# A change to a kernel

A Trainium2 kernel in raw Bass. Each change is traced through the code before it is run; then its result is given, and at the end why.

## The inputs

From the reference program:

~~~python
kernel_name = 'mk_vit_tower_cls_d1_tok_img1024_r4_01a92c'
~~~

The reference program's inputs, by name, type and shape:

~~~text
x: float32 [16, 96, 96, 3]
cls_tok: float32 [1, 1, 256]
L0_tok_W_proj: float32 [256, 768]
L0_tok_b_proj: float32 [256]
L0_tok_pos_emb: float32 [36, 256]
L0_attn_Wq: float32 [256, 256]
L0_attn_Wk: float32 [256, 256]
L0_attn_Wv: float32 [256, 256]
L0_attn_Wo: float32 [256, 256]
L0_attn_bo: float32 [256]
L0_attn_betas: float32 [1, 4, 1, 1]
L0_attn_mem: float32 [4, 64, 64]
L0_attn_z: float32 [4, 64, 1]
L0_ffn_ln_gamma: float32 [256]
L0_ffn_ln_beta: float32 [256]
L0_ffn_router_w: float32 [8, 256]
L0_ffn_w12: float32 [8, 2048, 256]
L0_ffn_w3: float32 [8, 256, 1024]
~~~

## The kernel

This version passes the check below. Parts that the changes do not touch are left out, as marked.

~~~python
from contextlib import ExitStack
import numpy as np
import concourse.bass as bass
from concourse import mybir
F32 = mybir.dt.float32
F32R = mybir.dt.float32r
BF16 = mybir.dt.bfloat16
U32 = mybir.dt.uint32
ALU = mybir.AluOpType
ACT = mybir.ActivationFunctionType
AX_X = mybir.AxisListType.X
P = 128
D = 256
KD = D // P
IMAGES, SIDE, PATCH, CHANNELS = 16, 96, 16, 3
NPATCH = (SIDE // PATCH) ** 2
S = NPATCH + 1
T = IMAGES * S
KE = PATCH * PATCH * CHANNELS // P
IMG_PER_GROUP = P // S
G_ROWS = IMG_PER_GROUP * S
# ... lines 22 to 28 stand in the diff
CAP = -(-T * TOPK * 5 // (4 * EXPERTS))
NS = CAP
TILE_SLOTS = (P, NS - P)
LANES = (P, 48)
ROW = 288
TOP_AT, TOPI_AT, TOKEN_AT = D, D + 8, D + 16
AREA = 640
# ... lines 36 to 40 left out
MASKED = -3.0e38
def vit_tower(nc, xT, wpT, pos_cls, bias_rows, wqkvoT, bo, betas, mem_diag, z4, gamma, beta, routerT, w12T, w3T,
              c_mask, c_before, c_ident, c_token, c_head, c_expert, c_area, out):
    with ExitStack() as ctx:
        def sb(name, shape, dt=F32):
            return ctx.enter_context(nc.sbuf_tensor(name, shape, dt))
        def sem(name):
            return ctx.enter_context(nc.semaphore(name))
        bank = [ctx.enter_context(nc.psum_tensor(f"bank{i}", [P, 512], F32)) for i in range(8)]
# ... lines 50 to 52 left out
        ident = sb("ident", [P, P])
# ... lines 54 to 73 left out
        def sb1(name, shape, dt=F32):
            return dense.enter_context(nc.sbuf_tensor(name, shape, dt))
        pos = sb1("pos", [G_ROWS, D])
        bias = sb1("bias", [G_ROWS, D])
        ident_bf = sb1("ident_bf", [G_ROWS, G_ROWS], BF16)
        mask_bf = sb1("mask_bf", [G_ROWS, G_ROWS], BF16)
        mask = sb1("mask", [G_ROWS, G_ROWS])
        before = sb1("before", [G_ROWS, G_ROWS])
        x_flat = sb1("x_flat", [P, GROUPS * KE * G_ROWS])
        x_sb = x_flat[:, :].rearrange("p (g k c) -> p g k c", g=GROUPS, k=KE)
        x_taken = [0]
        def in_x_space(rows, a, b, c):
            start = x_taken[0]
            x_taken[0] += a * b * c
            return x_flat[0:rows, start:start + a * b * c].rearrange("p (a b c) -> p a b c", a=a, b=b)
        wp_sb = sb1("wp_sb", [P, KE, D])
        w_sb = sb1("w_sb", [P, 4, KD, D])
        bo_b = sb1("bo_b", [G_ROWS, D])
        area_row = sb1("area_row", [1, EXPERTS])
        token_info = sb1("token_info", [G_ROWS, GROUPS])
# ... lines 94 to 102 stand in the diff
        hn = sb1("hn", [G_ROWS, GROUPS, D])
        TP = GROUPS * G_ROWS
        WP, XG = KE * D, KE * G_ROWS
        wp_hi = sb1("wp_hi", [P, KE, D], F32R)
        wp_lo = sb1("wp_lo", [P, KE, D], F32R)
        x_hi, x_lo = ([sb1(f"x_{n}{b}", [P, KE, G_ROWS], F32R)[:, :, :] for b in range(2)] for n in ("hi", "lo"))
        w_hi = sb1("w_hi", [P, 3, KD, D], F32R)
        w_lo = sb1("w_lo", [P, 3, KD, D], F32R)
        hnT_lo = sb1("hnT_lo", [P, KD, TP], F32R)
        hnT_hi = sb1("hnT_hi", [P, KD, TP], F32R)
        v_sb = sb1("v_sb", [G_ROWS, GROUPS, D])
        qT = sb1("qT", [P, 2, T])
        kT = sb1("kT", [P, 2, T])
# ... lines 116 to 124 stand in the diff
        negmax = sb1("negmax", [G_ROWS, GROUPS, HEADS])
        psums = sb1("psums", [G_ROWS, GROUPS, HEADS])
        aoT = in_x_space(P, 2, 2, G_ROWS)
        xnT = in_x_space(P, 2, KD, G_ROWS)
# ... lines 129 to 141 left out
        yT = sb("yT", [P, KD, NS])
        w_slot = sb("w_slot", [P, EXPERTS, 2])
        slot_token = sb("slot_token", [P, EXPERTS, 2], U32)
        yw = [[sb(f"yw{b}_{s}", [P, D]) for s in range(2)] for b in range(2)]
# ... lines 146 to 152 stand in the diff
        x_lo_done = sem("x_lo_done")
        w_hi_done = sem("w_hi_done")
        w_lo_done = sem("w_lo_done")
        hnT_lo_done = sem("hnT_lo_done")
# ... lines 157 to 159 left out
        in_attn = sem("in_attn")
# ... lines 161 to 163 left out
        h_copied = sem("h_copied")
# ... lines 165 to 172 left out
        qk_in_psum = sem("qk_in_psum")
        q_done = sem("q_done")
        k_done = sem("k_done")
        qneg_done = sem("qneg_done")
        qexp_done = sem("qexp_done")
        sq_done = sem("sq_done")
        gate_exp = sem("gate_exp")
# ... lines 180 to 185 stand in the diff
        gate_in_psum = sem("gate_in_psum")
        memgate_done = sem("memgate_done")
        mem_done = sem("mem_done")
# ... lines 189 to 233 left out
        def cols(g):
            return slice(g * G_ROWS, g * G_ROWS + ROWS[g])
        WIDE = [(m, n) for n in range(2) for m in range(2)]
# ... lines 237 to 243 stand in the diff
        ROUTER_BANKS = (7, 7, 7, 3, 2, 0)
        block = ctx.enter_context(nc.Block())
        @block.sync
        def _(sp):
            for g in range(2):
# ... lines 249 to 260 stand in the diff
            sp.dma_start(z_sb[:, :, :], z4).then_inc(in_attn, 16)
            sp.dma_start(mem_bd[:, :, :], mem_diag).then_inc(in_attn, 16)
            sp.dma_start(head_rows[:, :, :], c_head).then_inc(in_attn, 16)
            sp.dma_start(gamma_t[:, :], gamma).then_inc(in_ffn, 16)
            sp.dma_start(beta_t[:, :], beta).then_inc(in_ffn, 16)
            sp.dma_start(router_sb[:, :, :], routerT).then_inc(in_ffn, 16)
            sp.dma_start(before[:, :], c_before).then_inc(in_ffn, 16)
            sp.dma_start(expert_iota[:, :], c_expert.partition_broadcast(G_ROWS)).then_inc(in_ffn, 16)
            sp.dma_start(expert_of[:, :], c_expert.partition_broadcast(P)).then_inc(in_ffn, 16)
            sp.dma_start(area_row[:, :], c_area).then_inc(in_ffn, 16)
            sp.dma_start(token_info[:, :], c_token).then_inc(in_ffn, 16)
            sp.wait_ge(rows_cleared, 1)
# ... lines 273 to 276 left out
            for b in range(2):
                sp.dma_start(w12[b][:, :], w12T[b]).then_inc(w12_in[b], 16)
                sp.dma_start(w3[b][:, :, :], w3T[b]).then_inc(w3_in[b], 16)
            for g in range(GROUPS):
                sp.wait_ge(h2_done, g + 1)
                sp.dma_start(out[g * G_ROWS:g * G_ROWS + ROWS[g], :], h2[0:ROWS[g], g, :]).then_inc(h2_stored, 16)
# ... lines 283 to 298 left out
        def _(pe):
            E_BANK, T_BANK, V_BANK = (0, 1), (2, 3), (4, 5)
            def embed(g):
# ... lines 302 to 307 left out
                for k in range(KE):
# ... lines 309 to 313 left out
                    mm = pe.matmul(o, x_lo[g % 2][:, k, :], wp_hi[:, k, :], start=False, stop=(k == KE - 1))
                mm.then_inc(embed_done, 1)
            def turn_hn(g):
# ... lines 317 to 322 left out
                for k in range(KD):
                    tr = pe.transpose(bank[T_BANK[g % 2]][:, k * P:k * P + R], hn[0:R, g, k * P:(k + 1) * P], ident[0:R, 0:R])
                tr.then_inc(hnT_in_psum, 1)
            def value(g):
                full = slice(g * G_ROWS, (g + 1) * G_ROWS)
                pe.wait_ge(hnT_done, g + 1)
                pe.wait_ge(hnT_lo_done, g + 1)
                if g == 0:
                    pe.wait_ge(w_hi_done, 1)
                    pe.wait_ge(w_lo_done, 1)
# ... lines 333 to 335 left out
                for k in range(KD):
                    pe.matmul(o, hnT_hi[:, k, full], w_hi[:, 2, k, :], start=(k == 0), stop=False)
                    pe.matmul(o, hnT_hi[:, k, full], w_lo[:, 2, k, :], start=False, stop=False)
                    mm = pe.matmul(o, hnT_lo[:, k, full], w_hi[:, 2, k, :], start=False, stop=(k == KD - 1))
                mm.then_inc(v_in_psum, 1)
            def keep_warm(passes):
                pe.wait_ge(in_wp[0], 16)
                for n in range(passes):
# ... lines 344 to 350 stand in the diff
                    pe.matmul(o, w_hi[:, which, k, rows], hnT_hi[:, k, half(hf)], start=(k == 0), stop=False)
                    pe.matmul(o, w_hi[:, which, k, rows], hnT_lo[:, k, half(hf)], start=False, stop=False)
                    mm = pe.matmul(o, w_lo[:, which, k, rows], hnT_hi[:, k, half(hf)], start=False, stop=(k == KD - 1))
                mm.then_inc(qk_in_psum, 1)
            keep_warm(2)
            for t in range(GROUPS + 3):
                if t < GROUPS:
                    embed(t)
                if t == GROUPS + 1:
                    pe.wait_ge(w_hi_done, 2)
                    pe.wait_ge(w_lo_done, 2)
                    for n in range(2):
# ... lines 363 to 397 stand in the diff
                pe.wait_ge(k_done, 2 if g == 0 else 4)
                if g >= 2:
                    pe.wait_ge(exp_done, g - 1)
                for hh in range(2):
                    pe.matmul(bank[S_BANK[g % 2][hh]][0:R, 0:2 * R].rearrange("p (h c) -> p h c", h=2), ident_bf[:, 0:R],
                              mask_bf[:, 0:R].unsqueeze(1).broadcast_to([G_ROWS, 2, R]), start=True, stop=False, skip_group_check=True)
                for hd in range(HEADS):
                    rows = slice(HD * (hd % 2), HD * (hd % 2) + HD)
                    mm = pe.matmul(bank[S_BANK[g % 2][hd % 2]][0:R, (hd // 2) * R:(hd // 2 + 1) * R], qT[rows, hd // 2, cols(g)],
                                   kT[rows, hd // 2, cols(g)], start=False, stop=True, skip_group_check=True)
                mm.then_inc(s_in_psum, 1)
            def turn_probs(g):
# ... lines 410 to 416 stand in the diff
                    tr = pe.transpose(bank[PT_BANK][0:R, hd * R:(hd + 1) * R], probs[0:R, g % 2, hd, 0:R], ident[0:R, 0:R])
                tr.then_inc(pT_in_psum, 1)
            def attend(g):
                R = ROWS[g]
                pe.wait_ge(pT_done, g + 1)
                if g == 0:
                    pe.wait_ge(memgate_done, 4)
                if g >= 1:
                    pe.wait_ge(ao_done, g)
                for hd in range(HEADS):
                    rows = slice(HD * (hd % 2), HD * (hd % 2) + HD)
                    mm = pe.matmul(bank[PV_BANK][rows, (hd // 2) * R:(hd // 2 + 1) * R],
                                   v_sb[0:R, g, hd * HD:(hd + 1) * HD], probsT[0:R, g % 2, hd, 0:R], start=True, stop=True)
                mm.then_inc(pv_done, 1)
# ... lines 431 to 433 left out
            def project(g):
                R = ROWS[g]
                if g == 0:
                    pe.wait_ge(mem_done, 4)
# ... lines 438 to 443 stand in the diff
                                   start=(k == 0), stop=(k == 1))
                mm.then_inc(wo_done, 1)
            def turn_xn(g):
                R = ROWS[g]
# ... lines 448 to 453 left out
                for k in range(KD):
                    tr = pe.transpose(bank[ROUTER_BANKS[g]][:, k * P:k * P + R], rowbuf[0:R, g, k * P:(k + 1) * P], ident[0:R, 0:R])
                tr.then_inc(xnT_in_psum, 1)
            def route(g):
                R = ROWS[g]
                pe.wait_ge(xnT_done, g + 1)
                for k in range(KD):
                    mm = pe.matmul(bank[ROUTER_BANKS[g]][0:R, 2 * P:2 * P + EXPERTS], xnT[:, g % 2, k, 0:R],
                                   router_sb[:, k, :], start=(k == 0), stop=(k == KD - 1))
                mm.then_inc(logits_in_psum, 1)
            def count(g):
                R = ROWS[g]
                o = bank[ROUTER_BANKS[g]][0:R, 2 * P + EXPERTS:2 * P + 2 * EXPERTS]
                pe.wait_ge(logits_read, g + 1)
                pe.matmul(o, ones_bf[0:1, 0:R], area_bf[:, :], start=True, stop=False)
                for past in range(g):
                    pe.matmul(o, ones_bf[:, 0:R], hot[:, past, :], start=False, stop=False)
# ... lines 471 to 481 stand in the diff
                    order = ((6, route), (3, turn_probs), (4, project), (6, count), (5, turn_xn), (0, score), (3, attend))
                else:
                    order = ((3, turn_probs), (4, project), (3, attend), (6, route), (5, turn_xn), (6, count))
                for lag, stage in order:
                    if 0 <= t - lag < GROUPS and not (stage == score and t - lag < 2):
# ... lines 487 to 492 stand in the diff
                pe.wait_ge(rows_back[e], 48)
                if e >= 1:
                    pe.wait_ge(xb_done, KD * e)
                for k in range(KD):
                    for s, n in enumerate(TILE_SLOTS):
                        tr = pe.transpose(bank[XB_BANK][:, k * D + s * P:k * D + s * P + n], rows_in[0:n, e, s, k * P:(k + 1) * P],
                                          ident[0:n, 0:n])
                tr.then_inc(xT_in_psum, 1)
            def gate_up(e, fc):
# ... lines 502 to 508 left out
                for part in range(2):
                    o = bank[GU_BANK[step % len(GU_BANK)]][:, part * NS:(part + 1) * NS]
                    for k in range(KD):
                        mm = pe.matmul(o, w[:, part, k, :], xb[b][:, k, :], start=(k == 0), stop=(k == KD - 1))
                mm.then_inc(gate_up_in_psum, 1)
            def down(e, fc):
# ... lines 515 to 520 left out
                for k in range(KD):
                    mm = pe.matmul(bank[YT_BANK[k]][:, 0:NS], w3[e % 2][:, fc, k * P:(k + 1) * P], hid[:, step % 4, :],
                                   start=(fc == 0), stop=(fc == FC - 1))
                    if step == STEPS - 1 and k == 0:
                        mm.then_inc(last_half, 1)
                mm.then_inc(down_done, 1)
            def turn_y(e):
# ... lines 528 to 530 left out
                for s, n in enumerate(TILE_SLOTS):
                    for k in range(KD):
                        tr = pe.transpose(bank[Y_BANK][0:n, s * D + k * P:s * D + (k + 1) * P], yT[:, k, s * P:s * P + n], ident[:, :])
                tr.then_inc(y_in_psum, 1)
            def turn_last_y():
# ... lines 536 to 539 left out
                for s, n in enumerate(TILE_SLOTS):
                    for k in range(KD):
                        tr = pe.transpose(bank[(Y_BANK, XB_BANK)[s]][0:n, k * P:(k + 1) * P], yT[:, k, s * P:s * P + n], ident[:, :])
                    tr.then_inc(y_in_psum, 1)
            def keep_busy(passes):
                pe.wait_ge(w12_in[0], 16)
# ... lines 546 to 552 stand in the diff
                    gate_up(e, fc)
                    if fc >= 2:
                        down(e, fc - 2)
                    elif e >= 1:
# ... lines 557 to 565 left out
        def _(act):
            for n, ks in enumerate(WP_HALVES):
                act.dma_start(wp_sb[:, ks, :], wpT[:, ks, :]).then_inc(in_wp[n], 16)
            act.dma_start(ident[:, :], c_ident).then_inc(in_ident, 16)
            def copy_hnT(g):
# ... lines 571 to 574 left out
                act.activation(hnT_hi[:, :, cols(g)], bank[2 + g % 2][:, 0:2 * P].rearrange("p (k c) -> p k c", k=KD)[:, :, 0:R],
                               ACT.Copy).then_inc(hnT_done, 1)
            def copy_v(g):
                R = ROWS[g]
                act.wait_ge(v_in_psum, g + 1)
                act.activation(v_sb[0:R, g, :], bank[4 + g % 2][0:R, 0:D], ACT.Copy).then_inc(v_done, 1)
            def split_x(g):
                act.wait_ge(in_x[g], 16)
                if g >= 2:
                    act.wait_ge(embed_done, g - 1)
                act.activation(x_hi[g % 2], x_sb[:, g, :, :], ACT.Copy).then_inc(x_hi_done, 1)
            def split_wp(n):
# ... lines 587 to 595 stand in the diff
            split_x(1)
            split_w(2)
            for t in range(GROUPS + 3):
                if t + 2 < GROUPS:
# ... lines 600 to 640 stand in the diff
                if t >= 2:
                    act.wait_ge(pT_in_psum, t - 1)
                for hd in range(HEADS):
                    a = act.activation(probs[0:R, t % 2, hd, 0:R], bank[S_BANK[t % 2][hd % 2]][0:R, (hd // 2) * R:(hd // 2 + 1) * R], ACT.Exp,
                                       bias=negmax[0:R, t, hd:hd + 1], accum_out=psums[0:R, t, hd:hd + 1])
                a.then_inc(exp_done, 1)
            def copy_probsT(g):
# ... lines 648 to 651 left out
                act.activation(probsT[0:R, g % 2, :, 0:R], bank[PT_BANK][0:R, 0:HEADS * R].rearrange("p (h c) -> p h c", h=HEADS),
                               ACT.Copy).then_inc(pT_done, 1)
            def copy_xnT(g):
# ... lines 655 to 660 left out
                for k in range(KD):
                    a = act.activation(xnT[:, g % 2, k, 0:R], bank[ROUTER_BANKS[g]][:, k * P:k * P + R], ACT.Identity,
                                       scale=gamma_t[:, k:k + 1], bias=beta_t[:, k:k + 1])
                a.then_inc(xnT_done, 1)
            def copy_gate(n):
# ... lines 666 to 682 stand in the diff
                for k in range(KD):
                    act.activation(xb[e % 2][:, k, :], bank[XB_BANK][:, k * D:k * D + NS], ACT.Identity,
                                   scale=gamma_t[:, k:k + 1], bias=beta_t[:, k:k + 1]).then_inc(xb_done, 1)
            def weigh():
                act.wait_ge(gap_done, 1)
                act.activation(e1[:, :, :], gap[:, :, :], ACT.Exp).then_inc(e1_done, 1)
# ... lines 689 to 694 left out
            def take_yT(e):
# ... lines 696 to 698 left out
                for k in range(KD):
                    act.activation(yT[:, k, :], bank[YT_BANK[k]][:, 0:NS], ACT.Copy).then_inc(yT_done, 1)
            def outputs(e):
                b = e % 2
                act.wait_ge(y_in_psum, e + 1)
                for s, n in enumerate(TILE_SLOTS):
# ... lines 705 to 709 left out
                    act.activation(yw[b][s][0:n, :], bank[Y_BANK][0:n, s * D:(s + 1) * D], ACT.Copy,
                                   scale=w_slot[0:n, e, s:s + 1]).then_inc(yw_done[s], 1)
# ... lines 712 to 727 left out
            act.activation(yT[:, 0, :], bank[YT_BANK[0]][:, 0:NS], ACT.Copy).then_inc(yT_done, 1)
            act.wait_ge(y_in_psum, e + 1)
            act.wait_ge(scattered[e % 2][0], 16 * (e // 2))
            act.activation(yw[e % 2][0][0:P, :], bank[Y_BANK][0:P, 0:D], ACT.Copy, scale=w_slot[0:P, e, 0:1]).then_inc(yw_done[0], 1)
        @block.vector
        def _(dve):
            steps = [0]
            def then(ins):
                steps[0] += 1
                ins.then_inc(dve_step, 1)
# ... lines 738 to 744 stand in the diff
            dve.memset(hnT_lo[:, :, T:TP].bitcast(F32), 0.0)
            dve.memset(hnT_hi[:, :, T:TP].bitcast(F32), 0.0).then_inc(hnT_pad, 1)
            dve.memset(rows_in[:, :, :, :], 0.0).then_inc(rows_cleared, 1)
            def norm1(g):
                R = ROWS[g]
                dve.wait_ge(rstd1_done, g + 1)
                dve.tensor_scalar(hn[0:R, g, :], h[0:R, g, :], mv1[0:R, g, 0:1], rstd1[0:R, g:g + 1],
                                  ALU.subtract, ALU.mult).then_inc(hn_done, 1)
            def split_x(g):
                dve.wait_ge(x_hi_done, g + 1)
                dve.tensor_tensor(x_lo[g % 2], x_sb[:, g, :, :], x_hi[g % 2].bitcast(F32), ALU.subtract).then_inc(x_lo_done, 1)
            def split_hnT(g):
                R = ROWS[g]
                dve.wait_ge(hnT_done, g + 1)
                dve.tensor_tensor(hnT_lo[:, :, cols(g)], bank[2 + g % 2][:, 0:2 * P].rearrange("p (k c) -> p k c", k=KD)[:, :, 0:R],
                                  hnT_hi[:, :, cols(g)].bitcast(F32), ALU.subtract).then_inc(hnT_lo_done, 1)
            def split_wp(n):
                ks = WP_HALVES[n]
                dve.wait_ge(wp_hi_done, n + 1)
                dve.tensor_tensor(wp_lo[:, ks, :], wp_sb[:, ks, :], wp_hi[:, ks, :].bitcast(F32),
                                  ALU.subtract).then_inc(wp_lo_done, 1)
            def split_w(n):
                which = (2, 0, 1)[n]
                dve.wait_ge(w_hi_done, n + 1)
                dve.tensor_tensor(w_lo[:, which, :, :], w_sb[:, which, :, :], w_hi[:, which, :, :].bitcast(F32),
                                  ALU.subtract).then_inc(w_lo_done, 1)
# ... lines 771 to 776 left out
            for g in range(GROUPS):
# ... lines 778 to 781 left out
                dve.tensor_tensor(h[0:R, g, :], bank[g % 2][0:R, 0:D], pos[0:R, :], ALU.add).then_inc(h_copied, 1)
                dve.wait_ge(h_copied, g + 1)
                then(dve.bn_stats(stats[0:R, g, :], h[0:R, g, :]))
                then(dve.bn_aggr(mv1[0:R, g, :], stats[0:R, g, :]))
                dve.tensor_scalar(var1[0:R, g:g + 1], mv1[0:R, g, 1:2], EPS, None, ALU.add).then_inc(var1_done, 1)
                if g + 2 < GROUPS:
                    split_x(g + 2)
                if g in (0, 3, 4):
                    split_w((0, 3, 4).index(g))
                if g >= 2:
# ... lines 792 to 798 stand in the diff
            dve.wait_ge(in_ffn, 128)
            dve.wait_ge(rowbuf_set, 1)
            dve.tensor_copy(rowbuf[0:G_ROWS, :, TOKEN_AT], token_info[:, :])
            dve.tensor_copy(before_bf[:, :], before[:, :])
            dve.tensor_copy(area_bf[:, :], area_row[:, :])
            dve.wait_ge(gate_exp, 1)
            then(dve.tensor_scalar(gate[:, :], gate[:, :], 1.0, None, ALU.add))
            then(dve.reciprocal(gate[:, :], gate[:, :]))
# ... lines 807 to 819 stand in the diff
                for hh in range(2):
                    max_ins = dve.tensor_reduce(negmax[0:R, g, hh::2], bank[S_BANK[g % 2][hh]][0:R, 0:2 * R].rearrange("p (h c) -> p h c", h=2),
                                                AX_X, ALU.max)
# ... lines 823 to 836 stand in the diff
                then(dve.reciprocal(psums[0:R, g, :], psums[0:R, g, :]))
                then(dve.tensor_tensor(psums[0:R, g, :], psums[0:R, g, :], keep[0:R, :], ALU.mult))
                dve.tensor_tensor(probs[0:R, g % 2, :, 0:R], probs[0:R, g % 2, :, 0:R],
                                  psums[0:R, g, :].unsqueeze(2).broadcast_to([R, HEADS, R]), ALU.mult).then_inc(pn_done, 1)
            def add_memory(g):
                R = ROWS[g]
                dve.wait_ge(pv_done, g + 1)
                if g == 0:
                    dve.wait_ge(mem_done, 4)
                if g >= 2:
                    dve.wait_ge(wo_done, g - 1)
                dve.tensor_tensor(aoT[:, g % 2, :, 0:R], bank[PV_BANK][:, 0:2 * R].rearrange("p (m c) -> p m c", m=2),
                                  memT[:, :, cols(g)], ALU.add).then_inc(ao_done, 1)
            def residual(g):
                R = ROWS[g]
                dve.wait_ge(wo_done, g + 1)
                dve.tensor_tensor(h2[0:R, g, :], bank[WO_BANK][0:R, 0:D], h[0:R, g, :], ALU.add).then_inc(h2_done, 1)
# ... lines 854 to 856 left out
                dve.tensor_scalar(var2[0:R, g:g + 1], mv2[0:R, g, 1:2], 1.0 + EPS, EPS * EPS, ALU.mult, ALU.add).then_inc(var2_done, 1)
            def norm2(g):
                R = ROWS[g]
                dve.wait_ge(rstd2_done, g + 1)
                dve.tensor_scalar(rowbuf[0:R, g, 0:D], h2[0:R, g, :], mv2[0:R, g, 0:1], rstd2[0:R, g:g + 1],
                                  ALU.subtract, ALU.mult).then_inc(xn_done, 1)
            def rank(g):
# ... lines 864 to 872 left out
                then(dve.tensor_tensor(hots[0:R, :, :], expert_iota[0:R, :].unsqueeze(1).broadcast_to([R, 2, EXPERTS]),
                                       top_i[:, 0:2].unsqueeze(2).broadcast_to([R, 2, EXPERTS]), ALU.is_equal))
                dve.tensor_tensor(hot[0:R, g, :], hots[0:R, 0, :], hots[0:R, 1, :], ALU.add).then_inc(hot_done, 1)
            def send(g):
                R = ROWS[g]
                dve.wait_ge(count_done, g + 1)
                then(dve.tensor_tensor(placed[0:R, :, :], hots[0:R, :, :],
                                       bank[ROUTER_BANKS[g]][0:R, 2 * P + EXPERTS:2 * P + 2 * EXPERTS].unsqueeze(1).broadcast_to([R, 2, EXPERTS]), ALU.mult))
# ... lines 881 to 895 stand in the diff
                    for n in (2 * t - 4, 2 * t - 3):
                        memory_part(n, *WIDE[n])
            for b in range(2):
# ... lines 899 to 901 left out
            def slots_before():
# ... lines 903 to 908 left out
                dve.tensor_tensor(gap[:, :, :], rows_in[:, :, :, TOP_AT + 1], rows_in[:, :, :, TOP_AT], ALU.subtract).then_inc(gap_done, 1)
            def slots_after():
# ... lines 911 to 915 left out
                dve.tensor_tensor(w_slot[:, :, :], w_slot[:, :, :], e1[:, :, :], ALU.mult).then_inc(slots_done, 1)
# ... lines 917 to 936 left out
            dve.tensor_scalar(yw[e % 2][1][0:n, :], bank[XB_BANK][0:n, 0:D], w_slot[0:n, e, 1:2], None, ALU.mult).then_inc(yw_done[1], 1)
        @block.gpsimd
        def _(pool):
            pool.memset(rowbuf[:, :, :], 0.0).then_inc(rowbuf_set, 1)
            pool.wait_ge(in_pos, 32)
            pool.tensor_tensor(pos[:, :], pos[:, :], bias[:, :], ALU.add).then_inc(pos_done, 1)
# ... lines 943 to 947 left out
            def send(g):
                n = -(-ROWS[g] // 16) * 16
                pool.wait_ge(dest_done, g + 1)
                if g == 0:
                    pool.wait_ge(area_cleared, 16)
                for k in range(TOPK):
# ... lines 954 to 966 stand in the diff
                if e == 0:
                    pool.wait_ge(slots_done, 1)
                pool.indirect_dma_start(out=out, out_offset=bass.IndirectOffsetOnAxis(ap=slot_token[0:n, e, s:s + 1], axis=0),
                                        in_=yw[b][s][0:n, :], in_offset=None, bounds_check=T - 1, oob_is_err=False,
                                        compute_op=ALU.add).then_inc(scattered[b][s], 16)
# ... lines 972 to 978 left out
def _constants():
    q = np.arange(G_ROWS)
    seen = (q[:, None] // S == q[None, :] // S) & (q[:, None] >= q[None, :])
    mask = np.where(seen, 0, MASKED).astype(np.float32)
# ... lines 983 to 992 stand in the diff
    import concourse.bacc as bacc
    from concourse.bass_utils import run_bass_kernel_spmd
    side = SIDE // PATCH
    def to_partitions(a, k):
        return a.reshape(k, P, -1).transpose(1, 0, 2)
    patches = np.asarray(x).reshape(IMAGES, side, PATCH, side, PATCH, CHANNELS).transpose(0, 1, 3, 2, 4, 5).reshape(IMAGES, NPATCH, -1)
    tokens = np.pad(patches, ((0, 0), (1, 0), (0, 0))).reshape(T, -1)
    tokens = np.pad(tokens, ((0, GROUPS * G_ROWS - T), (0, 0))).reshape(GROUPS, G_ROWS, KE, P)
# ... lines 1001 to 1006 left out
    for n in range(HEADS):
        rows = slice(n % 2 * HD, (n % 2 + 1) * HD)
# ... lines 1009 to 1011 left out
    arrays = [
        tokens.transpose(0, 3, 2, 1),
        to_partitions(np.asarray(L0_tok_W_proj).T, KE),
        np.tile(image_rows, (IMG_PER_GROUP, 1)),
        np.tile(bias_rows, (IMG_PER_GROUP, 1)),
        np.stack([to_partitions(w, KD) for w in weights], axis=1),
# ... lines 1018 to 1033 left out
~~~

## The check

Each version is built for the chip and then run in the instruction-level simulator with its race detector on. The run must end, and the outputs must be finite and agree with the reference within bounds. A version can fail by a data race, a semaphore race, a deadlock, NaN or inf, wrong values, a read of memory that it has not written, or a refusal by the build. The simulator fills memory that was never written with NaN and refuses most reads of bytes that still belong to an earlier tile. The race detector takes semaphore waits and drains, with what follows from them, as order. Queue order serves between TensorE's matmuls and transposes, except in the row-tile case below; on another engine it does not order a compute instruction's write after an earlier compute instruction's read, whatever the distance. It also counts as data races, when nothing orders them, two engines on one PSUM bank and 32-partition quadrant, reads included; two matmuls from different row tiles of one tiling mode into one bank and quadrant; and two Pool instructions in which different Q7 cores both read or both write the same 16 partitions, the cores being counted from each operand's start partition. A wait on an engine's compute instruction covers its earlier compute instructions. Most reads of SBUF or PSUM bytes last written under another tensor's name are refused, padding included.

## Change 1, to the kernel above

~~~diff
--- before.py
+++ after.py
@@ -22,7 +22,7 @@
 GROUPS = -(-T // G_ROWS)
 ROWS = [min(G_ROWS, T - g * G_ROWS) for g in range(GROUPS)]
 HEADS, HD = 4, 64
-HALF = T // 2
+HALF = GROUPS // 2 * G_ROWS + 1
 EXPERTS, TOPK = 8, 2
 F = 1024
 FC = F // P
@@ -94,9 +94,8 @@
         router_sb = sb1("router_sb", [P, KD, EXPERTS])
         mem_bd = sb1("mem_bd", [P, 2, P])
         z_sb = sb1("z_sb", [P, 2, HEADS])
-        head_rows = sb1("head_rows", [HEADS, 2, P])
-        head_rows_r = sb1("head_rows_r", [HEADS, 2, P], F32R)
-        eps_den = sb1("eps_den", [HEADS, 1])
+        head_rows = sb1("head_rows", [2 * HEADS, 2, P])
+        head_rows_r = sb1("head_rows_r", [2 * HEADS, 2, P], F32R)
         gate = sb1("gate", [P, HEADS])
         keep = sb1("keep", [G_ROWS, HEADS])
         h = sb1("h", [G_ROWS, GROUPS, D])
@@ -116,9 +115,9 @@
         qneg = sb1("qneg", [P, 2, T])
         sqT = sb1("sqT", [P, 2, T])
         memT = qneg
-        denT = in_x_space(HEADS, 1, 1, T)[:, 0, 0]
-        denT_hi = sb1("denT_hi", [HEADS, T], F32R)
-        denT_lo = sb1("denT_lo", [HEADS, T], F32R)
+        den = sb1("den", [G_ROWS, GROUPS, HEADS])
+        den_split = sb1("den_split", [G_ROWS, GROUPS, 2, HEADS], F32R)
+        denT = sb1("denT", [2 * HEADS, T], F32R)
         memgate = in_x_space(P, 1, 2, HALF)[:, 0]
         probs = in_x_space(G_ROWS, 2, HEADS, G_ROWS)
         probsT = in_x_space(G_ROWS, 2, HEADS, G_ROWS)
@@ -146,7 +145,7 @@
         in_wp = [sem(f"in_wp{n}") for n in range(2)]
         in_x = [sem(f"in_x{g}") for g in range(GROUPS)]
         in_ident = sem("in_ident")
-        in_w = sem("in_w")
+        in_w = [sem(f"in_w{n}") for n in range(3)]
         wp_hi_done = sem("wp_hi_done")
         wp_lo_done = sem("wp_lo_done")
         x_hi_done = sem("x_hi_done")
@@ -180,6 +179,8 @@
         gate_done = sem("gate_done")
         den_in_psum = sem("den_in_psum")
         den_done = sem("den_done")
+        denT_in_psum = sem("denT_in_psum")
+        denT_done = sem("denT_done")
         den_read = sem("den_read")
         mem_gated = sem("mem_gated")
         mem_in_psum = sem("mem_in_psum")
@@ -237,7 +238,11 @@
         QK_BANK = (6, 7, 0, 1)
         WP_HALVES = (slice(0, KE // 2), slice(KE // 2, KE))
         def half(n):
-            return slice(n * HALF, (n + 1) * HALF)
+            return (slice(0, HALF), slice(HALF, T))[n]
+        WIDTH = (HALF, T - HALF)
+        MEM_HALF = (slice(0, HALF - 2), slice(HALF - 2, T))
+        DEN_HALF = (slice(0, GROUPS // 2 * G_ROWS), slice(GROUPS // 2 * G_ROWS, T))
+        HALF_GROUPS = (range(0, GROUPS // 2), range(GROUPS // 2, GROUPS))
         S_BANK = ((2, 3), (0, 1))
         PT_BANK = 4
         PV_BANK, WO_BANK = 5, 6
@@ -249,12 +254,14 @@
                 sp.dma_start(x_sb[:, g, :, :], xT[g]).then_inc(in_x[g], 16)
             sp.dma_start(pos[:, :], pos_cls).then_inc(in_pos, 16)
             sp.dma_start(bias[:, :], bias_rows).then_inc(in_pos, 16)
-            sp.wait_ge(in_x[0], 16)
-            sp.dma_start(x_sb[:, 2, :, :], xT[2]).then_inc(in_x[2], 16)
-            sp.dma_start(w_sb[:, :, :, :], wqkvoT).then_inc(in_w, 16)
-            sp.wait_ge(in_x[1], 16)
-            for g in range(3, GROUPS):
+            for g in range(2, GROUPS):
+                sp.wait_ge(in_x[g - 2], 16)
                 sp.dma_start(x_sb[:, g, :, :], xT[g]).then_inc(in_x[g], 16)
+                if g == 3:
+                    sp.dma_start(w_sb[:, 2, :, :], wqkvoT[:, 2, :, :]).then_inc(in_w[0], 16)
+                if g == 4:
+                    sp.dma_start(w_sb[:, 0:2, :, :], wqkvoT[:, 0:2, :, :]).then_inc(in_w[1], 16)
+            sp.dma_start(w_sb[:, 3, :, :], wqkvoT[:, 3, :, :]).then_inc(in_w[2], 16)
             sp.dma_start(mask[:, :], c_mask).then_inc(in_attn, 16)
             sp.dma_start(bo_b[:, :], bo.partition_broadcast(G_ROWS)).then_inc(in_attn, 16)
             sp.dma_start(gate[:, :], betas.partition_broadcast(P)).then_inc(in_attn, 16)
@@ -344,7 +351,7 @@
                     pe.matmul(bank[7][:, :], wp_sb[:, 0, 0:P], wp_sb[:, 0:2, :].rearrange("p k d -> p (k d)"), start=True, stop=True)
             def project_in(which, n):
                 m, hf = WIDE[n]
-                o, rows = bank[QK_BANK[n]][:, 0:HALF], slice(m * P, (m + 1) * P)
+                o, rows = bank[QK_BANK[n]][:, 0:WIDTH[hf]], slice(m * P, (m + 1) * P)
                 if which == 1:
                     pe.wait_ge(q_done, n + 1)
                 for k in range(KD):
@@ -363,35 +370,43 @@
                         project_in(0, n)
                 if 2 <= t <= GROUPS + 1:
                     turn_hn(t - 2)
+                if t == GROUPS + 2:
+                    pe.wait_ge(w_hi_done, 3)
+                    pe.wait_ge(w_lo_done, 3)
+                    for n in range(2):
+                        project_in(1, n)
                 if t >= 3:
                     value(t - 3)
-            pe.wait_ge(h_copied, GROUPS)
-            for n in range(2, len(WIDE)):
-                project_in(0, n)
-            pe.wait_ge(w_hi_done, 3)
-            pe.wait_ge(w_lo_done, 3)
-            for n in range(len(WIDE)):
-                project_in(1, n)
             def memory_den(hf):
                 pe.wait_ge(v_done, GROUPS)
                 pe.wait_ge(sq_done, 2 * hf + 2)
                 if hf == 1:
                     pe.wait_ge(den_read, 1)
-                for m in range(2):
-                    mm = pe.matmul(bank[PT_BANK][0:HEADS, 0:HALF], z_sb[:, m, :], sqT[:, m, half(hf)], start=(m == 0), stop=(m == 1))
+                for g in HALF_GROUPS[hf]:
+                    for m in range(2):
+                        mm = pe.matmul(bank[PT_BANK][0:ROWS[g], g * HEADS:(g + 1) * HEADS], sqT[:, m, cols(g)], z_sb[:, m, :],
+                                       start=(m == 0), stop=(m == 1))
                 mm.then_inc(den_in_psum, 1)
+            def turn_den(hf):
+                pe.wait_ge(den_done, hf + 1)
+                for n, g in enumerate(HALF_GROUPS[hf]):
+                    R = ROWS[g]
+                    tr = pe.transpose(bank[(PV_BANK, PT_BANK)[hf]][0:2 * HEADS, n * G_ROWS:n * G_ROWS + R],
+                                      den_split[0:R, g, :, :].bitcast(F32).rearrange("p s h -> p (s h)"), ident[0:R, 0:R])
+                tr.then_inc(denT_in_psum, 1)
             def memory(n):
                 m, hf = WIDE[n]
-                pe.wait_ge(den_done, hf + 1)
+                tokens = MEM_HALF[hf]
+                W = tokens.stop - tokens.start
+                pe.wait_ge(denT_done, hf + 1)
                 if n == 0:
                     pe.wait_ge(mem_gated, 1)
                 if n >= 1:
                     pe.wait_ge(memgate_done, n)
                 if n >= 2:
                     pe.wait_ge(mem_done, n - 1)
-                pe.matmul(bank[PV_BANK][:, 0:HALF], head_rows_r[:, m, :], denT_hi[:, half(hf)], start=True, stop=False)
-                pe.matmul(bank[PV_BANK][:, 0:HALF], head_rows_r[:, m, :], denT_lo[:, half(hf)], start=False, stop=True).then_inc(gate_in_psum, 1)
-                pe.matmul(bank[6 + n % 2][:, 0:HALF], mem_bd[:, m, :], sqT[:, m, half(hf)],
+                pe.matmul(bank[PV_BANK][:, 0:W], head_rows_r[:, m, :], denT[:, tokens], start=True, stop=True).then_inc(gate_in_psum, 1)
+                pe.matmul(bank[6 + n % 2][:, 0:W], mem_bd[:, m, :], sqT[:, m, tokens],
                           start=True, stop=True).then_inc(mem_in_psum, 1)
             def score(g):
                 R = ROWS[g]
@@ -410,7 +425,7 @@
                 R = ROWS[g]
                 pe.wait_ge(pn_done, g + 1)
                 if g == 0:
-                    pe.wait_ge(den_read, 2)
+                    pe.wait_ge(denT_done, 2)
                 if g >= 1:
                     pe.wait_ge(pT_done, g)
                 for hd in range(HEADS):
@@ -438,6 +453,8 @@
                 if g >= 1:
                     pe.wait_ge(h2_done, g)
                 pass_time(bank[WO_BANK][:, D:2 * D], 1)
+                if g == 0:
+                    pe.wait_ge(in_w[2], 16)
                 pe.wait_ge(ao_done, g + 1)
                 for k in range(2):
                     mm = pe.matmul(bank[WO_BANK][0:R, 0:D], aoT[:, g % 2, k, 0:R], w_sb[:, 3, k, :],
@@ -471,11 +488,18 @@
                 pe.wait_ge(hot_done, g + 1)
                 pe.matmul(o, before_bf[0:R, 0:R], hot[0:R, g, :], start=False, stop=True).then_inc(count_done, 1)
             memory_den(0)
+            pe.wait_ge(h_copied, GROUPS)
+            for n in range(2, len(WIDE)):
+                project_in(0, n)
+            for n in range(2, len(WIDE)):
+                project_in(1, n)
+            turn_den(0)
             pe.wait_ge(mask_set, 1)
             score(0)
             memory_den(1)
             score(1)
             memory(0)
+            turn_den(1)
             memory(1)
             for t in range(GROUPS + 6):
                 if t < GROUPS + 2:
@@ -487,6 +511,7 @@
                         stage(t - lag)
                     if t == 3 and stage == turn_probs:
                         memory(2)
+                    if t == 3 and stage == score:
                         memory(3)
             GU_BANK, YT_BANK, XB_BANK, Y_BANK = (0, 1, 2, 7), (3, 4), 5, 6
             def turn_x(e):
@@ -546,7 +571,7 @@
                 pe.wait_ge(h2_done, GROUPS)
                 for n in range(passes):
                     pe.matmul(bank[Y_BANK][:, :], w12[0][:, 0:P], w12[0][:, 0:512], start=True, stop=True)
-            keep_busy(5)
+            keep_busy(7)
             turn_x(0)
             for e in range(EXPERTS):
                 for fc in range(FC):
@@ -587,9 +612,20 @@
                 act.wait_ge(in_wp[n], 16)
                 act.activation(wp_hi[:, WP_HALVES[n], :], wp_sb[:, WP_HALVES[n], :], ACT.Copy).then_inc(wp_hi_done, 1)
             def split_w(which):
-                if which == 2:
-                    act.wait_ge(in_w, 16)
+                act.wait_ge(in_w[0 if which == 2 else 1], 16)
                 act.activation(w_hi[:, which, :, :], w_sb[:, which, :, :], ACT.Copy).then_inc(w_hi_done, 1)
+            def copy_q(n):
+                m, hf = WIDE[n]
+                act.wait_ge(qk_in_psum, n + 1 + 2 * hf)
+                act.activation(qT[:, m, half(hf)], bank[QK_BANK[n]][:, 0:WIDTH[hf]], ACT.Copy).then_inc(q_done, 1)
+            def exp_q(n):
+                m, hf = WIDE[n]
+                act.wait_ge(qneg_done, n + 1)
+                act.activation(qneg[:, m, half(hf)], qneg[:, m, half(hf)], ACT.Exp).then_inc(qexp_done, 1)
+            def copy_k(n):
+                m, hf = WIDE[n]
+                act.wait_ge(qk_in_psum, n + 3 + 2 * hf)
+                act.activation(kT[:, m, half(hf)], bank[QK_BANK[n]][:, 0:WIDTH[hf]], ACT.Copy).then_inc(k_done, 1)
             split_wp(0)
             split_x(0)
             split_wp(1)
@@ -600,41 +636,31 @@
                     split_x(t + 2)
                 if t in (1, 2):
                     split_w(t - 1)
+                if t == GROUPS:
+                    act.wait_ge(in_attn, 96)
+                    act.activation(gate[:, :], gate[:, :], ACT.Exp, scale=-1.0).then_inc(gate_exp, 1)
+                if t == GROUPS + 1:
+                    copy_q(0)
+                    copy_q(1)
                 if 2 <= t <= GROUPS + 1:
                     copy_hnT(t - 2)
+                if t == GROUPS + 2:
+                    exp_q(0)
+                    exp_q(1)
+                    copy_k(0)
+                    copy_k(1)
                 if t >= 3:
                     copy_v(t - 3)
-            act.wait_ge(in_attn, 96)
-            act.activation(gate[:, :], gate[:, :], ACT.Exp, scale=-1.0).then_inc(gate_exp, 1)
-            def copy_q(n):
-                m, hf = WIDE[n]
-                act.wait_ge(qk_in_psum, n + 1)
-                act.activation(qT[:, m, half(hf)], bank[QK_BANK[n]][:, 0:HALF], ACT.Copy).then_inc(q_done, 1)
-            def exp_q(n):
-                m, hf = WIDE[n]
-                act.wait_ge(qneg_done, n + 1)
-                act.activation(qneg[:, m, half(hf)], qneg[:, m, half(hf)], ACT.Exp).then_inc(qexp_done, 1)
-            def copy_k(n):
-                m, hf = WIDE[n]
-                act.wait_ge(qk_in_psum, 4 + n + 1)
-                act.activation(kT[:, m, half(hf)], bank[QK_BANK[n]][:, 0:HALF], ACT.Copy).then_inc(k_done, 1)
-            def read_den(hf):
-                act.wait_ge(den_in_psum, hf + 1)
-                act.activation(denT[:, half(hf)], bank[PT_BANK][0:HEADS, 0:HALF], ACT.Identity, bias=eps_den[:, :]).then_inc(den_read, 1)
-            copy_q(0)
-            copy_q(1)
-            exp_q(0)
-            exp_q(1)
+            def turn_copy(hf):
+                act.wait_ge(denT_in_psum, hf + 1)
+                act.activation(denT[:, DEN_HALF[hf]], bank[(PV_BANK, PT_BANK)[hf]][0:2 * HEADS, 0:DEN_HALF[hf].stop - DEN_HALF[hf].start], ACT.Copy).then_inc(denT_done, 1)
             copy_q(2)
             copy_q(3)
-            copy_k(0)
+            copy_k(2)
             exp_q(2)
-            copy_k(1)
             exp_q(3)
-            copy_k(2)
             copy_k(3)
-            read_den(0)
-            read_den(1)
+            turn_copy(0)
             def softmax(t):
                 R = ROWS[t]
                 act.wait_ge(max_done, t + 1)
@@ -666,17 +692,21 @@
                 act.wait_ge(gate_in_psum, n + 1)
                 if n >= 2:
                     act.wait_ge(mem_done, n - 1)
-                act.activation(memgate[:, n % 2, :], bank[PV_BANK][:, 0:HALF], ACT.Copy).then_inc(memgate_done, 1)
+                tokens = MEM_HALF[WIDE[n][1]]
+                W = tokens.stop - tokens.start
+                act.activation(memgate[:, n % 2, 0:W], bank[PV_BANK][:, 0:W], ACT.Copy).then_inc(memgate_done, 1)
             softmax(0)
             copy_gate(0)
+            turn_copy(1)
             copy_gate(1)
             for t in range(GROUPS + 7):
                 for lag, stage in ((1, softmax), (5, copy_xnT), (2, copy_probsT)):
                     if 0 <= t - lag < GROUPS and not (stage == softmax and t - lag < 1):
                         stage(t - lag)
-                if t == 2:
-                    copy_gate(2)
-                    copy_gate(3)
+                    if t == 2 and stage == copy_probsT:
+                        copy_gate(2)
+                    if t == 3 and stage == softmax:
+                        copy_gate(3)
             GU_BANK, YT_BANK, XB_BANK, Y_BANK = (0, 1, 2, 7), (3, 4), 5, 6
             def take_tokens(e):
                 act.wait_ge(xT_in_psum, e + 1)
@@ -738,7 +768,7 @@
                 dve.wait_ge(dve_step, steps[0])
             dve.memset(minus_half[:, :], -0.5).then_inc(consts_set, 1)
             dve.memset(ones_bf[:, :], 1.0)
-            dve.memset(eps_den[:, :], 1e-6)
+            dve.memset(den[:, :, :], 1.0)
             dve.memset(dest[:, :, :], EXPERTS * AREA)
             dve.memset(logits[:, :, :], 0.0)
             dve.memset(hot[:, :, :], 0.0)
@@ -792,7 +822,24 @@
                     split_hnT(g - 2)
                 norm1(g)
             split_hnT(GROUPS - 2)
+            def q_min(n):
+                m, hf = WIDE[n]
+                dve.wait_ge(q_done, n + 1)
+                dve.tensor_scalar(qneg[:, m, half(hf)], qT[:, m, half(hf)], 0.0, None, ALU.min).then_inc(qneg_done, 1)
+            def feature(n):
+                m, hf = WIDE[n]
+                dve.wait_ge(qexp_done, n + 1)
+                dve.scalar_tensor_tensor(out=sqT[:, m, half(hf)], in0=qT[:, m, half(hf)], scalar=0.0,
+                                         in1=qneg[:, m, half(hf)], op0=ALU.max, op1=ALU.add).then_inc(sq_done, 1)
+            dve.wait_ge(in_attn, 96)
+            full = GROUPS - 1
+            dve.tensor_tensor(h[0:G_ROWS, 0:full, :], h[0:G_ROWS, 0:full, :], bo_b[:, :].unsqueeze(1).broadcast_to([G_ROWS, full, D]), ALU.add)
+            then(dve.tensor_tensor(h[0:ROWS[full], full, :], h[0:ROWS[full], full, :], bo_b[0:ROWS[full], :], ALU.add))
+            q_min(0)
+            q_min(1)
             split_hnT(GROUPS - 1)
+            feature(0)
+            feature(1)
             dve.wait_ge(in_attn, 96)
             dve.tensor_copy(head_rows_r[:, :, :], head_rows[:, :, :])
             dve.tensor_copy(mask_bf[:, :], mask[:, :]).then_inc(mask_set, 1)
@@ -807,13 +854,6 @@
             dve.tensor_scalar(keep[:, :], gate[0:G_ROWS, :], -1.0, 1.0, ALU.mult, ALU.add)
             mem_heads = mem_bd[:, :, :].rearrange("p m (h c) -> p (m h) c", h=2)
             dve.tensor_tensor(mem_heads, mem_heads, gate[:, :].unsqueeze(2).broadcast_to([P, HEADS, HD]), ALU.mult).then_inc(mem_gated, 1)
-            for n, (m, hf) in enumerate(WIDE):
-                dve.wait_ge(q_done, n + 1)
-                dve.tensor_scalar(qneg[:, m, half(hf)], qT[:, m, half(hf)], 0.0, None, ALU.min).then_inc(qneg_done, 1)
-            for n, (m, hf) in enumerate(WIDE):
-                dve.wait_ge(qexp_done, n + 1)
-                dve.scalar_tensor_tensor(out=sqT[:, m, half(hf)], in0=qT[:, m, half(hf)], scalar=0.0,
-                                         in1=qneg[:, m, half(hf)], op0=ALU.max, op1=ALU.add).then_inc(sq_done, 1)
             def row_max(g):
                 R = ROWS[g]
                 dve.wait_ge(s_in_psum, g + 1)
@@ -823,14 +863,25 @@
                 then(max_ins)
                 dve.tensor_scalar(negmax[0:R, g, :], negmax[0:R, g, :], -1.0, None, ALU.mult).then_inc(max_done, 1)
             def invert_den(hf):
+                groups = HALF_GROUPS[hf]
+                lo, hi = groups[0], groups[-1] + 1
+                even = hi if ROWS[hi - 1] == G_ROWS else hi - 1
+                dve.wait_ge(den_in_psum, hf + 1)
+                ins = dve.tensor_scalar(den[:, lo:even, :], bank[PT_BANK][0:G_ROWS, lo * HEADS:even * HEADS].rearrange("p (g h) -> p g h", h=HEADS),
+                                        1e-6, None, ALU.add)
+                if even < hi:
+                    ins = dve.tensor_scalar(den[0:ROWS[even], even, :], bank[PT_BANK][0:ROWS[even], even * HEADS:hi * HEADS], 1e-6, None, ALU.add)
+                ins.then_inc(den_read, 1)
                 dve.wait_ge(den_read, hf + 1)
-                then(dve.reciprocal(denT[:, half(hf)], denT[:, half(hf)]))
-                then(dve.tensor_copy(denT_hi[:, half(hf)], denT[:, half(hf)]))
-                dve.tensor_tensor(denT_lo[:, half(hf)], denT[:, half(hf)], denT_hi[:, half(hf)].bitcast(F32), ALU.subtract).then_inc(den_done, 1)
+                then(dve.reciprocal(den[:, lo:hi, :], den[:, lo:hi, :]))
+                then(dve.tensor_copy(den_split[:, lo:hi, 0, :], den[:, lo:hi, :]))
+                dve.tensor_tensor(den_split[:, lo:hi, 1, :], den[:, lo:hi, :], den_split[:, lo:hi, 0, :].bitcast(F32), ALU.subtract).then_inc(den_done, 1)
             def memory_part(n, m, hf):
                 dve.wait_ge(memgate_done, n + 1)
                 dve.wait_ge(mem_in_psum, n + 1)
-                dve.tensor_tensor(memT[:, m, half(hf)], bank[6 + n % 2][:, 0:HALF], memgate[:, n % 2, :], ALU.mult).then_inc(mem_done, 1)
+                tokens = MEM_HALF[hf]
+                W = tokens.stop - tokens.start
+                dve.tensor_tensor(memT[:, m, tokens], bank[6 + n % 2][:, 0:W], memgate[:, n % 2, 0:W], ALU.mult).then_inc(mem_done, 1)
             def normalise(g):
                 R = ROWS[g]
                 dve.wait_ge(exp_done, g + 1)
@@ -881,15 +932,22 @@
                 with nc.allow_low_precision(reason="whole row numbers, one of them not zero"):
                     dve.tensor_reduce(dest[0:R, g, :], placed[0:R, :, :], AX_X, ALU.add).then_inc(dest_done, 1)
             GU_BANK, YT_BANK, XB_BANK = (0, 1, 2, 7), (3, 4), 5
-            full = GROUPS - 1
-            dve.tensor_tensor(h[0:G_ROWS, 0:full, :], h[0:G_ROWS, 0:full, :], bo_b[:, :].unsqueeze(1).broadcast_to([G_ROWS, full, D]), ALU.add)
-            then(dve.tensor_tensor(h[0:ROWS[full], full, :], h[0:ROWS[full], full, :], bo_b[0:ROWS[full], :], ALU.add))
             invert_den(0)
+            q_min(2)
+            q_min(3)
+            feature(2)
+            feature(3)
             row_max(0)
+            invert_den(1)
             row_max(1)
-            invert_den(1)
-            for t in range(GROUPS + 7):
-                for lag, stage in ((5, residual), (4, add_memory), (1, row_max), (6, rank), (5, norm2), (6, send), (2, normalise)):
+            for t in range(GROUPS + 6):
+                if t < GROUPS + 2:
+                    order = ((5, residual), (4, add_memory), (1, row_max), (6, rank), (5, norm2), (6, send), (2, normalise))
+                elif t == GROUPS + 2:
+                    order = ((5, residual), (4, add_memory), (4, residual), (3, add_memory), (5, norm2), (6, rank), (6, send))
+                else:
+                    order = ((5, norm2), (4, residual), (6, rank), (6, send))
+                for lag, stage in order:
                     if 0 <= t - lag < GROUPS and not (stage == row_max and t - lag < 2):
                         stage(t - lag)
                 if t in (2, 3):
@@ -954,13 +1012,13 @@
                     pool.indirect_dma_start(out=rows_dram, out_offset=bass.IndirectOffsetOnAxis(ap=dest[0:n, g, k:k + 1], axis=0),
                                             in_=rowbuf[0:n, g, :], in_offset=None, bounds_check=EXPERTS * AREA - 1,
                                             oob_is_err=False).then_inc(rows_sent, 16)
-            for t in range(GROUPS + 1):
+            for t in range(GROUPS + 3):
                 if t < GROUPS:
                     R = ROWS[t]
                     pool.wait_ge(var2_done, t + 1)
                     pool.tensor_tensor(rstd2[0:R, t:t + 1], var2[0:R, t:t + 1], minus_half[0:R, :], ALU.pow).then_inc(rstd2_done, 1)
-                if t >= 1:
-                    send(t - 1)
+                if t >= 3:
+                    send(t - 3)
             def scatter(e, s):
                 b, n = e % 2, SCATTER_ROWS[s]
                 pool.wait_ge(yw_done[s], e + 1)
@@ -983,10 +1041,10 @@
     before = (q[:, None] < q[None, :]).astype(np.float32)
     expert = np.arange(EXPERTS, dtype=np.float32)
     token = (np.minimum(q[:, None] + G_ROWS * np.arange(GROUPS)[None, :], T) - FAR).astype(np.float32)
-    head = np.zeros((HEADS, 2, P), np.float32)
+    head = np.zeros((2, HEADS, 2, P), np.float32)
     for n in range(HEADS):
-        head[n, n // 2, n % 2 * HD:(n % 2 + 1) * HD] = 1
-    return [mask, before, np.eye(P, dtype=np.float32), token, head, expert, AREA * expert[None, :]]
+        head[:, n, n // 2, n % 2 * HD:(n % 2 + 1) * HD] = 1
+    return [mask, before, np.eye(P, dtype=np.float32), token, head.reshape(2 * HEADS, 2, P), expert, AREA * expert[None, :]]
 def kernel(x, cls_tok, L0_tok_W_proj, L0_tok_b_proj, L0_tok_pos_emb, L0_attn_Wq, L0_attn_Wk, L0_attn_Wv, L0_attn_Wo,
            L0_attn_bo, L0_attn_betas, L0_attn_mem, L0_attn_z, L0_ffn_ln_gamma, L0_ffn_ln_beta, L0_ffn_router_w,
            L0_ffn_w12, L0_ffn_w3):
~~~

### Trace

1. Hunks in order.
   - HALF: 296 becomes 3*111+1 = 334.
   - `head_rows`, `head_rows_r` become 8 rows; `eps_den` goes.
   - `den`, `den_split`, `denT` replace the old `denT` (x space), `denT_hi`, `denT_lo`.
   - `in_w` becomes three semaphores; `denT_in_psum`, `denT_done` are new.
   - `half`, `WIDTH`, `MEM_HALF` (0:332, 332:592), `DEN_HALF` (0:333, 333:592), `HALF_GROUPS` are set.
   - SP: weight load split in three.
   - PE: first-half K projection moves into the loop, second-half Q/K after `memory_den(0)`; den is token-major, transposed by `turn_den` through banks 5 and 4; waits in `turn_probs` and `project`; `memory(3)` moves; `keep_busy(7)`.
   - ACT: Q/K copies into the loop, `turn_copy`, `copy_gate` placement.
   - DVE: den memset; bias add on `h`, `q_min`, `feature` moved up; `invert_den` rewritten; tail orders.
   - Pool: `send` lags by 3. Constants: `head` doubled.

2. Numbers: T=592, G_ROWS=111, GROUPS=6, ROWS=[111]*5+[37], KE=6. The x space holds 3996 floats. The printed users now take 668+888+888+444+444 = 3332, against 3848 before, so the area shrinks. The new tensors (96+192+2368 B) replace two of 2368 B and `eps_den`.

3. Does any weight read outrun the split load? ACT `split_w(2)` waits `in_w[0]`, and `split_w(0)`, `split_w(1)` wait `in_w[1]`. DVE reads `w_sb` after `w_hi_done`. Slice 3 is read only in `project`, after `pe.wait_ge(in_w[2], 16)`. Before these loads SP waits only on its own x loads. Covered.

4. Does `project_in(0, 0)` at t=7 read unready columns? It takes tokens 0:334, which include column 333 of group 3. `value(3)` at t=6 waited `hnT_done` and `hnT_lo_done` at 4. Covered.

5. Projection counts. PE issues Q0,Q1,K0,K1,Q2,Q3,K2,K3. `copy_q` waits 1,2,5,6 and `copy_k` waits 3,4,7,8, which match. Banks 0 and 1 are guarded by `h_copied` at 6; reuse of 6 and 7 by `q_done`.

6. Could the new loop order deadlock? DVE `q_min(0)` waits Q0, which PE issues at t=7 after `value(3)`; that needs `split_hnT(3)`, done in DVE's g=5 trip. `split_hnT(5)` needs `copy_hnT(5)` at ACT t=7, which follows only Q copies. `feature(0)` needs `exp_q(0)` at ACT t=8, behind `copy_v(4)`, whose `value(4)` needs `split_hnT(4)`, already issued. No cycle.

7. The moved bias add. DVE now runs, in order: the g=5 trip ending in `norm1(5)`; `split_hnT(GROUPS - 2)`; `dve.wait_ge(in_attn, 96)`; the add on `h[0:G_ROWS, 0:full, :]`; then `then(dve.tensor_tensor(h[0:ROWS[full], full, :], ...))`, with full=5. `norm1` reads `h[0:R, g, :]`. Are those reads finished before the adds write?
   - Groups 0 to 4: `split_hnT(4)` waits `hnT_done` at 5, which follows from the ACT copy of group 4, after the PE transpose of `hn` group 4, after `norm1(4)`. That closes the first add.
   - Group 5: `norm1(5)` reads `h[0:37, 5, :]` and signals `hn_done` 6. The second add writes the same bytes. The waits between are `hnT_done` at 5, which concerns group 4's transpose, and `in_attn` at 96, which concerns loads. Neither follows from `hn_done` 6.
   - The `then` wrapper waits only after it has issued its instruction, so its wait follows the write. The first add has no wait after it.

   The write to `h` group 5 therefore has only DVE queue order against the earlier read. Under the stated check, queue order outside TensorE does not order a compute instruction's write after an earlier compute instruction's read. The Trainium skill likewise warns, for VectorE, that its DRAIN is a start-to-start gap and not a data-visibility fence.

8. Does an unseen line close it? The lines from `norm1(g)` at the loop's end to the adds are printed contiguously. Only the waits of `turn_hn` are hidden, and group 4's transpose runs at t=6, before group 5's at t=7; a wait there for `hn_done` 6 would be surplus to its own need of 5. In the old place, `then` waits on the gate, plus the sequence through `sq_done`'s producers, stood between; the move drops them.

9. Den path. `memory_den` writes bank 4 `[0:ROWS[g], g*4:(g+1)*4]` after `v_done` 6; the second half waits `den_read` 1. `invert_den(1)`: lo=3, hi=6, even=5; group 5 writes rows 0:37, and rows 37:111 hold the memset 1.0, so `reciprocal` meets no unwritten byte. Its wait on `den_read` orders the reads. Per-group `start=True` clears bits, not data, as the Trainium skill's PSUM page states, and each sum is complete before the next starts.

10. `turn_den(0)` uses bank 5 columns 0:333, `turn_den(1)` bank 4 columns 0:259; these equal the `DEN_HALF` widths. `memory(0)` waits `denT_done` 1 before overwriting bank 5, and `turn_probs(0)` waits `denT_done` 2 for bank 4. The row order (s h) matches the doubled `head`, so hi and lo sum.

11. Later order. `memory(3)` waits `memgate_done` 3, from `copy_gate(2)` at ACT t=2; `copy_gate(3)` follows `softmax(2)`, which needs `score(2)` from PE t=2. DVE's tail reaches `rank(5)` and `send(5)` at t=11, inside `range(GROUPS + 6)`. Pool at t=5 waits `var2_done` 6, from DVE t=9, whose `norm2(4)` needs only Pool t=4. No cycle.

12. Weighing: values, shapes and waits elsewhere hold on the printed lines. The one fault is the unordered overwrite of `h[0:37, 5, :]` after `norm1(5)` reads it. The missing edge does not depend on timing, so the race detector should report it. Forecast: a data race.

Verdict before the run: it fails with a data race (chance of passing: 9 in 100).

### Result

The version passed the check. It also gave the right result on a Trainium2 chip.

## Why change 1 passed

A near version deadlocked:

~~~text
DeadlockException: Deadlock detected!
simulate(): machine quiescent with 34 timeline(s) still parked — deadlock:
  core 0 I-1406: parked on SemWait { wait: SyncWait { sync_type: semaphore, id: 135, ant_name: Some("qk_in_psum"), wait_mode: sem_ge_imm, wait_value: Some(5), wait_reg: None }, receive_overhead_ns: 8 }
  core 0 I-1931: parked on SemWait { wait: SyncWait { sync_type: semaphore, id: 143, ant_name: Some("den_in_psum"), wait_mode: sem_ge_imm, wait_value: Some(1), wait_reg: None }, receive_overhead_ns: 7 }
[cut]
~~~

From that version to this one:

~~~diff
--- before.py
+++ after.py
@@ -617,5 +617,5 @@
             def copy_q(n):
                 m, hf = WIDE[n]
-                act.wait_ge(qk_in_psum, n + 1)
+                act.wait_ge(qk_in_psum, n + 1 + 2 * hf)
                 act.activation(qT[:, m, half(hf)], bank[QK_BANK[n]][:, 0:WIDTH[hf]], ACT.Copy).then_inc(q_done, 1)
             def exp_q(n):
@@ -625,5 +625,5 @@
             def copy_k(n):
                 m, hf = WIDE[n]
-                act.wait_ge(qk_in_psum, 4 + n + 1)
+                act.wait_ge(qk_in_psum, n + 3 + 2 * hf)
                 act.activation(kT[:, m, half(hf)], bank[QK_BANK[n]][:, 0:WIDTH[hf]], ACT.Copy).then_inc(k_done, 1)
             split_wp(0)
~~~

The easiest break was the split projection order. PE now issues Q0, Q1, K0, K1, then `memory_den(0)`, and only then Q2, Q3, K2, K3. With `act.wait_ge(qk_in_psum, n + 3 + 2 * hf)`, `copy_k(0)` waits for 3, which K0 supplies.

The near version kept `4 + n + 1`, so `copy_k(0)` waited for 5, the wait on `qk_in_psum` in the message. The count then stood at 4, and the fifth increment is Q2, behind `memory_den(0)` on PE. That stage waits `v_done` at `GROUPS`, whose last increment comes from `copy_v(5)`, queued on ACT behind `copy_k(0)`. The cycle closes; `invert_den(0)` parks on `den_in_psum` 1 as a consequence. The rule comes from the code: a count must match the producers' issue order, and a wait holds everything after it on that engine.

The other changed line matters too: with `n + 1`, `copy_q(2)` would wait for 3, met by K0 before Q2 exists (not run alone).

The write to `h` group 5 after `norm1(5)` was accepted by the detector; the printed lines show no order between the two. The chip run gave the right result.

The trace in hindsight. Step 7 went wrong, and steps 8 and 12 built the verdict on it. It took `then(dve.tensor_tensor(h[0:ROWS[full], full, :], ...))` after `norm1(5)` as a certain race, though its own finding was only that no printed wait supplies the edge. The pass refutes that certainty; why the detector accepted the write is not shown. Step 8's "Only the waits of `turn_hn` are hidden" is false as well: lines 571 to 574 of `copy_hnT`, which feeds the `hnT_done` wait, are left out too, so the printed lines could not rule an edge out.

For the chip, step 7 leaned on the VectorE DRAIN warning, which concerns a read after a write. The cases measured there are stale reads, so the passage gives no support for harm from this write after a read; nor does it prove the write safe, since the page adds that a next op that is not held starts before the pipe empties.

Steps 5 and 6 did reach the place that decides the near version. The waits 1, 2, 5, 6 and 3, 4, 7, 8 recount correctly. Step 6, however, tested `copy_v(4)` and not `copy_v(5)` behind `copy_k(0)`, the link on which the near version locked.

To carry over. When projections are split and reordered around a stage that needs a later copy from the same engine, renumber every wait on the shared counter by the producers' new issue order and check which copies queue behind each wait.
